# A change to a kernel

A Trainium2 kernel in raw Bass. Each change is traced through the code before it is run; then its result is given, and at the end why.

## The inputs

From the reference program:

~~~python
kernel_name = 'mk_prb_d1_jaxref_r8_3a9162'
~~~

The reference program's inputs, by name, type and shape:

~~~text
L0_attn_x: float32 [8, 512, 128]
L0_attn_norm_w: float32 [128]
L0_attn_in_proj_w: float32 [512, 128]
L0_attn_conv_w: float32 [256, 1, 4]
L0_attn_conv_b: float32 [256]
L0_attn_x_proj_w: float32 [40, 256]
L0_attn_dt_proj_w: float32 [256, 8]
L0_attn_dt_proj_b: float32 [256]
L0_attn_A_log: float32 [256, 16]
L0_attn_D_param: float32 [256]
L0_attn_out_proj_w: float32 [128, 256]
L0_ffn_w_router: float32 [8, 128]
L0_ffn_w_gate: float32 [8, 128, 352]
L0_ffn_w_up: float32 [8, 128, 352]
L0_ffn_w_down: float32 [8, 352, 128]
~~~

## The kernel

This version passes the check below. Parts that the changes do not touch are left out, as marked.

~~~python
import numpy as np
import concourse.bass as bass
from concourse import mybir
from contextlib import ExitStack
FP32 = mybir.dt.float32
FP16 = mybir.dt.float16
ALU = mybir.AluOpType
ACT = mybir.ActivationFunctionType
AX = mybir.AxisListType
def build(nc, x, norm_w, w_in, conv_w, conv_b, x_proj, dt_proj, dt_b, a_log, d_par, w_out,
          w_router, w_gu, w_dn, ident, rank8, before, tri, lanes, lanes16, xn_rows, y_slots, b_rows, out):
    P = 128
    NB, T, H = 8, 512, 128
    TT = T // P
    NT = NB * TT
    NH = 2
    C = NH * P
    S = 16
    K = conv_w.shape[0]
    R = dt_proj.shape[0]
    E, F = w_gu.shape[0], w_gu.shape[2] // 2
    NF = 3
    FS = F // NF
    FW = F - (NF - 1) * FS
    FN = [FS] * (NF - 1) + [FW]
# ... lines 26 to 29 left out
    NW = 4
# ... lines 31 to 40 left out
    with ctx:
# ... lines 42 to 45 left out
        id_sb = sb("id_sb", [P, P])
# ... lines 47 to 58 left out
        wo_sb = sb("wo_sb", [P, NH, H])
        wr_sb = sb("wr_sb", [P, E])
        wgu_sb = [sb(f"wgu_sb{i}", [P, 2 * F]) for i in range(NW)]
        wd_sb = [sb(f"wd_sb{i}", [P, NF, H]) for i in range(NW)]
        x_sb = sb("x_sb", [P, NT, H])
        tmp = [sb(f"tmp{i}", [P, NT]) for i in range(2)]
        both = [sb(f"both{i}", [P, 2, NT]) for i in range(4)]
        mean = sb("mean", [P, NT])
        rstd, sxh = both[2][:, 0, :], both[2][:, 1, :]
        xn_all = sb("xn_all", [P, NT, H])
        xh_all = sb("xh_all", [P, NT, H])
# ... lines 70 to 81 left out
        p1 = sb("p1", [P, NT])
# ... lines 83 to 99 left out
        xs = [sb(f"xs{i}", [P, H]) for i in range(NXS)]
# ... lines 101 to 104 left out
        ys = [sb(f"ys{i}", [P, H]) for i in range(2)]
# ... lines 106 to 126 left out
        y_sb, y_end = by_time(g_sb), by_time(delta[0])
        b_ring = [xn_all[:, :, :].rearrange("p n h -> p (n h)")[:, i * CH * T:(i + 1) * CH * T].rearrange("p (s t) -> p s t", t=T)
                  for i in range(2)]
        c_ring = [xh_all[:, :, :].rearrange("p n h -> p (n h)")[:, i * CH * T:(i + 1) * CH * T].rearrange("p (s t) -> p s t", t=T)
                  for i in range(2)]
        win_sb = sp_e[:, 0, :]
        cw_sb = y_sb[:, :, :]
        part_of = lambda i: wgu_sb[i // 2][:, (i % 2) * NT * E:(i % 2 + 1) * NT * E].rearrange("p (n e) -> p n e", e=E)
        lg, key, oh1, oh2 = [part_of(i) for i in range(4)]
        rank = wgu_sb[2][:, 0:NT * E].rearrange("p (n e) -> p n e", e=E)
        count = wgu_sb[2][:, NT * E:NT * E + E]
        tkey = wgu_sb[0][0:1, 0:NJ * E].rearrange("p (j e) -> p j e", e=E)
        red4 = wgu_sb[1][:, 512:512 + NT * 4].rearrange("p (n e) -> p n e", e=4)
        red2 = wgu_sb[1][:, 640:640 + NT * 2].rearrange("p (n e) -> p n e", e=2)
        tred4 = wgu_sb[1][0:1, 0:NJ * 4].rearrange("p (j e) -> p j e", e=4)
        tred2 = wgu_sb[1][0:1, 288:288 + NJ * 2].rearrange("p (j e) -> p j e", e=2)
        lane128 = lanes16_sb[:, 0:P * NG8].rearrange("p (l n) -> p l n", n=NG8)
        lane72 = lanes16_sb[:, P * NG8:(P + NJ) * NG8].rearrange("p (l n) -> p l n", n=NG8)
        val = lanes16_sb[:, (P + NJ) * NG8:(P + NJ) * NG8 + NT]
        xh_flat = xhT[:, :, :].rearrange("p b t -> p (b t)")
        pair = lambda v: v.rearrange("p (c h) -> p c h", c=2)
        yg = [pair(xh_flat[:, i * 2 * T:(i + 1) * 2 * T]) for i in range(3)]
        yg += [u_sb[2][:, :, :]]
        assert NH * C == T and K == TT
        bank = [ctx.enter_context(nc.psum_tensor(f"bank{i}", [P, 512], FP32)) for i in range(8)]
        DBU = bank[0:2]
        XD = bank[5]
        HT = [bank[2 + q][:, :].rearrange("p (a c) -> p a c", a=2) for q in range(2)]
        YB = bank[2:4]
        FB = bank[4:6]
        GB, UB = bank[6], bank[7]
        DAB2, DAB3 = (bank[0], bank[1]), (bank[0], bank[1], bank[5])
        XHB, LGB, MAP = bank[6], bank[7], bank[6]
# ... lines 160 to 166 stand in the diff
                   v_out bc_mm bc_rdy z_mm z_rdy sp_exp sp_ln sp_rem sp_w sp_sum z_th delta_rdy du_rdy
                   dut_mm dut_rdy yb_mm g_rdy o_mm o_rdy o_out""".split()
        s = {k: sem(k) for k in names}
        def wait(eng, name, val):
            if val > 0:
                eng.wait_ge(s[name], val)
        SLOTS = [(1, k) for k in range(4, S)] + [(b, k) for b in (2, 3, 4) for k in range(S)] + [(5, k) for k in range(12)]
        assert len(SLOTS) == NJ
        TILE = {b * S + k: j for j, (b, k) in enumerate(SLOTS)}
        def tile(g):
            return TILE.get(g)
        HOT_STEP = {12: (0, 1), 13: (2, 3), 14: (4, 5), 15: (6, 7)}
        MAP_STEP = {13: (0, 1), 14: (2, 3), 15: (4, 5)}
        LOGITS_AT = {0: (1, 2), 1: (3,), 2: (4,), 3: (5,), 5: (6,), 6: (7,)}
        LATE_ROWS = {0: (24, 28), 4: (28, 32)}
        def b_turn(k):
            return {0: 4, 2: 5, 3: 6, 5: 7}.get(k)
        BY_PE = [k for k in range(1, S)] + [6 * S + k for k in (3, 5, 6, 7, 9, 11, 12, 13, 15)] + [7 * S + k for k in range(2, S)]
        BY_POOL = [n for n in range(S, NB * S) if n not in BY_PE]
        IN_SBUF = [0] + BY_PE[:-(S - 2)] + [7 * S + 1] + BY_PE[-(S - 2):]
        def turned_before(n):
            return sum(m < n for m in BY_PE)
        def pooled_before(n):
            return sum(m < n for m in BY_POOL)
        def da_of(n):
            return da[IN_SBUF.index(n) % ND]
        GATHER = {5: {14: (0,), 15: (1,)},
                  6: {2: (2, 3), 4: (4, 5), 5: (6,), 6: (7,), 8: (8,), 10: (9,), 11: (10,), 12: (11,), 14: (12,)},
# ... lines 195 to 213 stand in the diff
            return list(z_step(b)).index(k)
        def bank_of(b, m):
            return DAB2[m % 2] if 0 < b < 6 else DAB3[m % 3]
        def freed(b, m):
            if 0 < b < 6:
                return 2 * S * b + m - 1
            if m >= 3:
                return 2 * S * b + m - 2
            return 0 if b == 0 else 2 * S * (b - 1) + (2 * S - 1, 2 * S, 2 * S - 2 if b == 7 else 0)[m]
        own = [delta[1][:, 0:2, :], du[1][:, 0:2, :], g_sb[:, 0:2, :], u_sb[2][:, 0:2, :]]
        def turned(b):
            return b in (0, NB - 2, NB - 1)
        block = ctx.enter_context(nc.Block())
        x_v = x.rearrange("(n p) h -> p n h", p=P)
        out_v = out.rearrange("(n p) h -> p n h", p=P)
        FIRST, REST = 16 * 3, 16 * 11
        XP = ((0, 4), (4, 12), (12, 22), (22, 32))
        @block.sync
        def _(sp):
            for i, (n0, n1) in enumerate(XP):
                if i == 1:
                    sp.wait_ge(s["in_first"], FIRST)
                sp.dma_start(x_sb[:, n0:n1, :], x_v[:, n0:n1, :]).then_inc(s[f"in_x{i}"], 16)
            for dst, src_of in ((dtw_sb, dt_proj), (wr_sb[:, :], w_router), (xp_sb[:, :, :], x_proj),
                                (a_sb[:, :, :], a_log), (rank_sb[:, :], rank8), (before_sb[:, :], before), (tri_sb[:, :, :], tri),
                                (lanes_sb[:, :], lanes), (lanes16_sb[:, :], lanes16), (d_sb[:, :], d_par), (wo_sb[:, :, :], w_out)):
                sp.dma_start(dst, src_of).then_inc(s["in_rest"], 16)
            def rows_kept(b):
                sp.wait_ge(s["xn_w"], b * TT + TT)
                sp.dma_start(xn_rows[bass.ds(b * T, T), :].rearrange("(n p) h -> p n h", p=P),
                             xn_all[:, b * TT:(b + 1) * TT, :]).then_inc(s["xn_out"], 16)
            def store(j):
                wait(sp, "ys_rdy", j + 1)
# ... lines 247 to 309 left out
            sp.wait_ge(s["xn_out"], 16 * NB)
# ... lines 311 to 320 left out
            for b in range(NB - 1):
                sp.wait_ge(s["comb"], b + 1)
# ... lines 323 to 331 left out
        def correct(eng, ops, b, hf):
            eng.wait_ge(s["sp_corr"], b)
# ... lines 334 to 355 left out
        def _(act):
            for dst, src_of in ((win_sb[:, :], w_in), (nw_sb[:, :], norm_w), (id_sb[:, :], ident)):
# ... lines 358 to 360 left out
            def root(n, sl):
                act.wait_ge(s["st"], n)
                nc.scalar.activation(both[1][:, :, sl], both[0][:, :, sl], ACT.Sqrt).then_inc(s["rms_rt"], 1)
# ... lines 364 to 377 left out
            def decay(n):
                b, k = n // S, n % S
                i = IN_SBUF.index(n)
                for hf in range(NH):
                    if i >= ND:
                        act.wait_ge(s["h_rdy"], 2 * IN_SBUF[i - ND] + hf + 1)
                    if k == 0:
                        act.wait_ge(s["delta_rdy"], 2 * b + hf + 1)
                    nc.scalar.activation(da_of(n)[:, hf, :], delta[b % 2][:, hf, :], ACT.Exp,
                                         scale=a_sb[:, hf, k:k + 1]).then_inc(s["da_rdy"], 1)
# ... lines 388 to 397 left out
            def scaled(n):
                b, k = n // S, n % S
                q = b % 2
                if n == 1:
                    act.wait_ge(s["dut_rdy"], 2)
                elif n - 2 in BY_PE:
                    act.wait_ge(s["dbu_rdy"], 2 * turned_before(n - 1))
                else:
                    act.wait_ge(s["h_rdy"], 2 * (n - 1))
                    if b:
                        act.wait_ge(s["dut_rdy"], 2 * (b - 4))
                for t in range(TT):
                    last = nc.scalar.activation(dbuT[k % 2][:, t, :], duT[:, t, :], ACT.Copy,
                                                scale=bc_sb[q][:, t, k:k + 1])
                last.then_inc(s["dbuT_a"], 1)
            def input_turned(i):
                for c in range(2):
                    act.wait_ge(s["dut_mm"], 2 * i + c + 1)
                    at = bank[2 + c] if i == 0 else FB[1 - c]
                    nc.scalar.activation(duT[:, 2 * c:2 * c + 2, :], at[:, :].rearrange("p (a c) -> p a c", a=2),
                                         ACT.Copy).then_inc(s["dut_rdy"], 1)
            def step0(k):
                if 0 < k < S - 1:
                    scaled(k + 1)
                if k in z_step(0):
                    z_gate(0, k)
                if k + 2 < S:
                    decay(k + 2)
# ... lines 426 to 440 left out
                    logarithm(1)
                    ranks_out()
                if k == 9:
                    spread_choices()
                if k in (11, 14):
                    half_tanh(2, k // 14)
            def step(b, k):
                g = b * S + k
                prev, here, nxt, nn = tile(g - 1), tile(g), tile(g + 1), tile(g + 2)
                more = b < NB - 1
                if b < 6:
                    decay_bank(g, 1)
                elif b == 6:
                    if k == 0:
                        decay_bank(g, 1)
                        y_evac(b - 1)
                        input_turned(1)
                    if k + 1 < S and g + 1 not in BY_PE:
                        decay_bank(g + 1, 0)
                elif k == 0:
                    decay(g + 1)
                if k == 0 and b != 6:
                    y_evac(b - 1)
                if b == NB - 1 and k == TURNED + 2:
                    y_evac(b)
                if b == 7:
                    if k + 2 < S:
                        decay(g + 2)
                    if k == 0:
                        input_turned(2)
                    elif k + 1 < S:
                        scaled(g + 1)
                if prev is not None:
# ... lines 474 to 481 stand in the diff
                    decay_bank(g + 1, 1)
                elif b == 6 and k + 1 == S:
                    decay_bank(g + 1, 0)
                    decay_bank(g + 1, 1)
                if nxt is not None:
# ... lines 487 to 495 stand in the diff
                    weighted(n)
            def early(b, k):
                if k == ROWS_AT[b] + 1:
                    rows(b + 1)
                if k in STEPS_AT[b]:
                    magnitudes(b + 1, STEPS_AT[b].index(k))
                if k == LOG_AT[b]:
                    logarithm(b + 1)
                if k in (11, 14) and b + 2 < NB:
                    half_tanh(b + 2, k // 14)
            def weighted(n):
                act.wait_ge(s[f"gat{n % NG}"], 32 * (n // NG + 1))
                at = yg[n // TT % 4]
                v = at[:, 0, (n % TT) * H:(n % TT + 1) * H]
                nc.scalar.activation(v, v, ACT.Copy, scale=p1[:, n:n + 1]).then_inc(s["yg_a"], 1)
            def late(b, k):
                if k in STEPS_AT[b]:
                    vanishing(b + 1, STEPS_AT[b].index(k))
                if k == STEPS_AT[b][1] + 1:
                    rounded(b + 1)
                if k == LOG_AT[b] - (1 if b == 6 else 3):
                    corrected(b + 1)
                if k == COLS_AT.get(b):
                    columns(b + 1)
            def z_gate(b, k):
                i, hf = z_turn(b, k), z_step(b)[k]
                if i == 0:
                    wait(act, "g_rdy", 2 * b)
                act.wait_ge(s["z_mm"], 2 * b + i + 1)
                nc.scalar.activation(zs_sb[:, hf, :], z_bank(b)[:, :], ACT.Tanh, scale=0.5).then_inc(s["z_th"], 1)
            def y_evac(b):
                last = (b + 1) * S if b < NB - 1 else (NB - 1) * S + TURNED + 1
                for i in range(2):
                    wait(act, "acc_mm", 2 * last - 1 + i)
                    at = y_sb if b < NB - 1 else y_end
                    nc.scalar.activation(at[:, 2 * i:2 * i + 2, :], HT[i], ACT.Copy).then_inc(s["y_out"], 1)
# ... lines 532 to 535 left out
            def gate_out(j):
                act.wait_ge(s["g_mm"], j + 1)
                wait(act, "ga_rdy", j)
                nc.scalar.activation(th[:, :], GB[0:FW, 0:NF * P], ACT.Tanh, scale=0.5).then_inc(s["th_rdy"], 1)
            def out_out(j):
                wait(act, "dn_mm", j + 1)
                wait(act, f"ys_out{j % 2}", 16 * (j // 2))
                nc.scalar.activation(ys[j % 2][:, :], XD[:, P:P + H], ACT.Copy).then_inc(s["ys_rdy"], 1)
# ... lines 544 to 549 left out
            def half_tanh(c, hf):
# ... lines 551 to 554 left out
                at = u_sb[c % 3][:, hf, :]
                nc.scalar.activation(at, FB[0][:, :], ACT.Tanh, scale=0.5,
                                     bias=cbh_sb[:, hf:hf + 1]).then_inc(s["x_th"], 1)
                act.wait_ge(s["x_th"], 2 * (c - 1) + hf + 1)
                nc.scalar.activation(at, at, ACT.Identity, scale=0.5, bias=sign_sb[:, 2:3]).then_inc(s["x_half"], 1)
# ... lines 560 to 563 left out
            def magnitudes(c, hf):
# ... lines 565 to 567 left out
                at = FB[0 if c else hf]
                if c:
                    nc.scalar.activation(sp_m[:, hf, :], at[:, :], ACT.Relu, bias=dtb_sb[:, hf:hf + 1])
                nc.scalar.activation(sp_y[:, hf, :], at[:, :], ACT.Abs, bias=dtb_sb[:, hf:hf + 1]).then_inc(s["v_out"], 1)
# ... lines 572 to 577 left out
            def corrected(c):
                act.wait_ge(s["sp_w"], c)
                nc.scalar.activation(sp_e[:, :, :], sp_d[:, :, :], ACT.Identity, bias=sign_sb[:, 1:2]).then_inc(s["sp_corr"], 1)
            def logarithm(c):
                act.wait_ge(s["sp_corr"], c)
# ... lines 583 to 594 left out
            nc.scalar.activation(a_sb[:, :, :], a_sb[:, :, :], ACT.Exp).then_inc(s["a_ready"], 1)
# ... lines 596 to 602 left out
            act.wait_ge(s["a_ready"], 1)
            nc.scalar.activation(a_sb[:, :, :], a_sb[:, :, :], ACT.Copy, scale=-1.0).then_inc(s["a_ready"], 1)
# ... lines 605 to 608 left out
            act.wait_ge(s["a_ready"], 2)
            decay(0)
            decay(1)
            input_turned(0)
            scaled(1)
# ... lines 614 to 620 left out
        def _(pool):
# ... lines 622 to 638 left out
            def normal(n0, n1):
                for n in range(n0, n1):
                    nc.gpsimd.tensor_scalar(xn_all[:, n, :], x_sb[:, n, :], mean[:, n:n + 1], rstd[:, n:n + 1],
                                            ALU.subtract, ALU.mult).then_inc(s["xn_w"], 1)
            pool.wait_ge(s["st"], ST_NORM)
            normal(0, TT)
            pool.wait_ge(s["st"], 2 * ST_NORM)
# ... lines 646 to 648 left out
            for hf in range(NH):
                nc.gpsimd.tensor_scalar(dd_sb[:, hf, :], id_sb[:, :], d_sb[:, hf:hf + 1], 1.0, ALU.mult, ALU.mult).then_inc(s["dd_rdy"], 1)
            for b in range(NB):
                pool.wait_ge(s["xh_w"], b * TT + TT)
                pool.wait_ge(s["xn_w"], b * TT + TT)
# ... lines 654 to 707 left out
            def scaled(n):
                b, k = n // S, n % S
                if k == 0:
                    pool.wait_ge(s["du_rdy"], 2 * b + 2)
                c = k // CH
                if k % CH == 0 or n - 1 not in BY_POOL:
                    pool.wait_ge(s[f"b_in{c % 2}"], 16 * ((b - 1) * 2 + c // 2 + 1))
                pool.wait_ge(s["h_rdy"], 2 * (n - 1))
                for hf in range(NH):
                    nc.gpsimd.tensor_tensor(dbu[k % 2][:, hf, :], du[b % 2][:, hf, :], b_ring[c % 2][:, k % CH, :],
                                            ALU.mult).then_inc(s["dbu_p"], 1)
            def step(b, k):
                g = b * S + k
                if g + 1 in BY_POOL:
                    scaled(g + 1)
                j = tile(g)
                if j is not None and j + NXS - 1 < NJ:
                    load(j + NXS - 1)
                if b < NB - 1:
                    front(b + 1, (b + 1) % 2, k)
            def front(b, q, k):
                if k in RAISE_AT[b - 1]:
                    raise_sum(pool, nc.gpsimd, b, RAISE_AT[b - 1].index(k))
                if k in CORRECT_AT[b - 1]:
                    correct(pool, nc.gpsimd, b, CORRECT_AT[b - 1].index(k))
                if k in DELTA_AT[b - 1]:
                    softplus(pool, nc.gpsimd, b, q, (DELTA_AT[b - 1].index(k),))
                if k in SCALE_AT[b - 1]:
                    input_scale(pool, nc.gpsimd, b, q, (SCALE_AT[b - 1].index(k),))
            def gather(n):
                group = n // TT
                if n % TT == 0 and group >= 4:
                    pool.wait_ge(s["comb_mm"], group - 3)
                for c in range(2):
                    nc.gpsimd.indirect_dma_start(yg[group % 4][:, c, (n % TT) * H:(n % TT + 1) * H], None, y_slots,
                                                 bass.IndirectOffsetOnAxis(ap=slot[:, c, n:n + 1], axis=0)).then_inc(s[f"gat{n % NG}"], 16)
            def weighted(n):
# ... lines 745 to 750 stand in the diff
                for n in GATHER.get(b, {}).get(k, ()):
                    gather(n)
                for n in AT_POOL.get(b * S + k, ()):
                    weighted(n)
            pool.wait_ge(s["dbu_rdy"], 2 * (S - 2))
            scaled(S)
            def first_loads(k):
                if k == 1:
                    pool.wait_ge(s["xn_out"], 16 * NB)
                    pool.wait_ge(s["src_rdy"], 1)
                    load(0)
                load(k)
            for b in range(1, NB):
                for k in range(S):
                    step(b, k)
                    if b == 1 and 1 <= k < NXS - 1:
                        first_loads(k)
                    if b == 5 and k == min(GATHER[5]):
                        wait(pool, "ys_out0", 16 * NJ // 2)
                        wait(pool, "ys_out1", 16 * NJ // 2)
                        wait(pool, "z_rdy", 2 * (b + 1))
                    if b in GATHER:
                        gathers(b, k)
        @block.vector
        def _(dve):
            cnt = [0]
            def st(ins):
                cnt[0] += 1
                ins.then_inc(s["st"], 1)
                dve.wait_ge(s["st"], cnt[0])
            def stats(i):
                dve.wait_ge(s[f"in_x{i}"], 16)
                for n in range(*XP[i]):
                    nc.vector.bn_stats(stat[:, n, :], x_sb[:, n, :]).then_inc(s["stats_bn"], 1)
            def norms(n0, n1, roots):
                sl = slice(n0, n1)
# ... lines 787 to 790 left out
                dve.wait_ge(s["stats_bn"], n1)
                st(nc.vector.tensor_tensor(a, me, mo, ALU.subtract))
                st(nc.vector.tensor_tensor(var, stat[:, sl, 2], stat[:, sl, 5], ALU.add))
                st(nc.vector.scalar_tensor_tensor(a, a, 0.25, a, ALU.mult, ALU.mult))
                st(nc.vector.scalar_tensor_tensor(var, var, 1.0 / H, a, ALU.mult, ALU.add))
                st(nc.vector.tensor_scalar(both[0][:, 0, sl], var, LN_EPS, None, ALU.add))
                st(nc.vector.tensor_scalar(both[0][:, 1, sl], var, 1.0 + RMS_EPS, LN_EPS * RMS_EPS, ALU.mult, ALU.add))
                assert cnt[0] == begun + ST_ROOT
                st(nc.vector.tensor_tensor(mean[:, sl], me, mo, ALU.add))
                st(nc.vector.tensor_scalar(mean[:, sl], mean[:, sl], 0.5, None, ALU.mult))
                dve.wait_ge(s["rms_rt"], roots)
                st(nc.vector.reciprocal(inv, root))
                st(nc.vector.tensor_tensor(b, inv, inv, ALU.mult))
                st(nc.vector.tensor_tensor(b, b, under, ALU.mult))
                st(nc.vector.tensor_scalar(b, b, -0.5, 1.5, ALU.mult, ALU.add))
                st(nc.vector.tensor_tensor(inv, inv, b, ALU.mult))
                assert cnt[0] == begun + ST_NORM
            def rows_normed(n0, n1):
                for n in range(n0, n1):
                    nc.vector.tensor_scalar(xh_all[:, n, :], x_sb[:, n, :], mean[:, n:n + 1], sxh[:, n:n + 1],
                                            ALU.subtract, ALU.mult).then_inc(s["xh_w"], 1)
            def choices():
# ... lines 813 to 816 left out
                st(nc.vector.tensor_copy(lg, LGB[:, 0:NT * E].rearrange("p (n e) -> p n e", e=E)))
                for m, oh in ((m1, oh1), (m2, oh2)):
                    st(nc.vector.tensor_reduce(m[:, :], lg, AX.X, ALU.max))
                    st(nc.vector.tensor_tensor(key, lg, bcast(m), ALU.is_equal))
                    st(nc.vector.tensor_tensor(key, key, ranks, ALU.mult))
                    st(nc.vector.tensor_reduce(kk[:, :], key, AX.X, ALU.max))
                    last = nc.vector.tensor_tensor(oh, bcast(kk), ranks, ALU.is_equal)
                    if m is m1:
                        st(last)
                        st(nc.vector.scalar_tensor_tensor(lg, oh, -3.0e38, lg, ALU.mult, ALU.add))
                last.then_inc(s["oh_out"], 1)
            def weights():
                dve.wait_ge(s["exp_rt"], 1)
                st(nc.vector.tensor_scalar(p1[:, :], p2[:, :], 1.0, None, ALU.add))
                st(nc.vector.reciprocal(p1[:, :], p1[:, :]))
                st(nc.vector.tensor_tensor(p2[:, :], p2[:, :], p1[:, :], ALU.mult))
                st(nc.vector.tensor_scalar(p1[:, :], p1[:, :], 0.5, None, ALU.mult))
                st(nc.vector.tensor_scalar(p2[:, :], p2[:, :], 0.5, None, ALU.mult))
            def one_hots(g):
                n0, v0, i = g * NG8, g % (NT // NG8) * NG8, g % NSLOT
# ... lines 837 to 841 left out
                nc.vector.tensor_tensor(lo_oh[i][:, :, :], lane128, spread(lo16[:, n0:n0 + NG8], P), ALU.is_equal).then_inc(s["lo_rdy"], 1)
                nc.vector.tensor_tensor(hi_val[i][:, :, :], lane72, spread(hi16[:, n0:n0 + NG8], NJ), ALU.is_equal).then_inc(s["hi_set"], 1)
# ... lines 844 to 855 left out
            def scan(b, k, hf):
                n = b * S + k
                at = bank_of(b, 2 * k + hf)[:, :]
                dve.wait_ge(s["da_rdy"], 2 * n + hf + 1)
                if n in BY_PE:
                    dve.wait_ge(s["dbu_rdy"], 2 * turned_before(n) + hf + 1)
                    inp = at
# ... lines 863 to 872 left out
                nc.vector.tensor_tensor_scan(at, da_of(n)[:, hf, :] if n in IN_SBUF else at, inp, 0.0,
# ... lines 874 to 887 left out
                nc.vector.tensor_tensor(h_sb[k % 2][:, hf, :], bank_of(b, 2 * k + hf)[:, :], row, ALU.mult).then_inc(s["p_rdy"], 1)
# ... lines 889 to 894 left out
            def unit(c, hf):
                dve.wait_ge(s["x_half"], 2 * (c - 1) + hf + 1)
                at = u_sb[c % 3][:, hf, :]
                nc.vector.scalar_tensor_tensor(at, FB[0][:, :], cb_sb[:, hf:hf + 1], at,
                                               ALU.add, ALU.mult).then_inc(s["u_rdy"], 1)
            def store(b, at):
                wait(dve, "o_mm", b + 1)
                a_b = acc[:, bass.ds(b * TT, TT), :]
                nc.vector.tensor_tensor(a_b, at[:, :].rearrange("p (t c) -> p t c", t=TT), a_b,
                                        ALU.add).then_inc(s["o_rdy"], 1)
            def first_product(j):
                dve.wait_ge(s["th_rdy"], j + 1)
                wait(dve, "hid_rdy", j)
                nc.vector.scalar_tensor_tensor(ga[:, :], th[:, :], 1.0, GB[0:FW, 0:NF * P], ALU.add, ALU.mult).then_inc(s["ga_rdy"], 1)
            def second_product(j):
# ... lines 910 to 912 left out
                nc.vector.tensor_tensor(hid[j % 2][:, :], ga[:, :], UB[0:FW, 0:NF * P], ALU.mult).then_inc(s["hid_rdy"], 1)
            def combine(b):
                dve.wait_ge(s["comb_mm"], b + 1)
# ... lines 916 to 918 left out
                nc.vector.tensor_tensor(a_b, (GB, UB)[b % 2][:, :].rearrange("p (t c) -> p t c", t=TT), a_b,
                                        ALU.add).then_inc(s["comb"], 1)
            def step0(k):
# ... lines 922 to 927 left out
                if k == 5:
                    st(nc.vector.reciprocal(irms[:, :], sxh))
                    st(nc.vector.tensor_tensor(irms[:, :], irms[:, :], rstd, ALU.mult))
# ... lines 931 to 936 left out
                if k in z_step(0):
                    z_gate(0, k)
# ... lines 939 to 942 left out
            def step(b, k):
# ... lines 944 to 961 left out
                if k in z_step(b):
                    z_gate(b, k)
                if k in (11, 14) and b + 2 < NB:
                    unit(b + 2, k // 14)
                if b * S + k - 1 in SUM_AT:
                    combine(SUM_AT[b * S + k - 1])
            def z_gate(b, k):
                i, hf = z_turn(b, k), z_step(b)[k]
                dve.wait_ge(s["z_th"], 2 * b + i + 1)
                nc.vector.scalar_tensor_tensor(zs_sb[:, hf, :], zs_sb[:, hf, :], 1.0, z_bank(b)[:, :], ALU.add,
                                               ALU.mult).then_inc(s["z_rdy"], 1)
# ... lines 973 to 1020 left out
            dve.wait_ge(s["comb"], NB)
            for i in range(2):
                wait(dve, "o_mm", b + 1 + i)
                a_b = acc[:, b * TT + 2 * i:b * TT + 2 * i + 2, :]
                nc.vector.tensor_tensor(a_b, (GB, UB)[i][:, 0:2 * H].rearrange("p (t c) -> p t c", t=2), a_b,
                                        ALU.add).then_inc(s["o_rdy"], 1)
        @block.tensor
        def _(pe):
            MM = nc.tensor.matmul
            wk_flat = wk_sb[:, :, :].rearrange("p k c -> p (k c)")
            def keep(at, start=True):
                MM(at, id_sb[:, :], wk_flat[:, 0:at.shape[1]], start=start, stop=True, skip_group_check=True)
            def xh_turn(b):
                if b > 0:
                    pe.wait_ge(s["xhT_c"], b)
                for t in range(TT):
                    pe.wait_ge(s["xh_w"], b * TT + t + 1)
                    last = nc.tensor.transpose(XHB[:, t * P:(t + 1) * P], xh_all[:, b * TT + t, :], id_sb[:, :])
                last.then_inc(s["xh_pe"], 1)
            def logits(b):
                pe.wait_ge(s["xhT_c"], b + 1)
                for t in range(TT):
                    MM(LGB[:, (b * TT + t) * E:(b * TT + t + 1) * E], xhT[:, b, K - 1 + t * P:K - 1 + (t + 1) * P], wr_sb[:, :],
                       start=True, stop=True).then_inc(s["lgmm"], 1)
            def totals():
                pe.wait_ge(s["sel_rdy"], 1)
                pe.wait_ge(s["ones"], 1)
                for i in range(2):
                    last = MM(LGB[:, i:i + 1], sel_v[:, i * P:(i + 1) * P], one_sb[:, :], start=True, stop=True)
                last.then_inc(s["tot_mm"], 1)
            def ranking():
                pe.wait_ge(s["tot_out"], 1)
                col = lambda i: totc[:, i:i + 1].to_broadcast([P, P])
                MM(LGB[:, 0:NT * E], before_sb[:, :], sel_v, start=True, stop=False)
                for i in range(2):
                    MM(LGB[:, 0:NT * E], col(i), tri_sb[:, i, 0:NT * E], start=False, stop=(i == 1))
                for i in range(2):
                    last = MM(LGB[:, NT * E:NT * E + E], col(i), tri_sb[:, i, NT * E:], start=(i == 0), stop=(i == 1))
                last.then_inc(s["rk_mm"], 1)
            def inverse(g):
                pe.wait_ge(s["lo_rdy"], g + 1)
                pe.wait_ge(s["hi_rdy"], g + 1)
                for i in range(NG8):
                    MM(MAP[:, 0:NJ], lo_oh[g % NSLOT][:, :, i], hi_val[g % NSLOT][:, :, i], start=(g == 0 and i == 0),
                       stop=(g == 7 and i == NG8 - 1)).then_inc(s["map_mm"], 1)
            sel_v = sel[:, :, :].rearrange("p n e -> p (n e)")
            def dbu_turn(b, k, halves=(0, 1)):
                n = b * S + k
                pe.wait_ge(s["dbuT_a"], turned_before(n) + 1)
                for hf in halves:
                    wait(pe, "p_rdy", freed(b, 2 * k + hf))
                    at = bank_of(b, 2 * k + hf)
                    for t in range(TT):
                        last = nc.tensor.transpose(at[:, t * P:(t + 1) * P], dbuT[k % 2][:, t, hf * P:(hf + 1) * P], id_sb[:, :])
                    last.then_inc(s["dbu_rdy"], 1)
            def input_turn(b, q):
# ... lines 1077 to 1085 left out
                for i in range(2):
                    for t in (2 * i, 2 * i + 1):
                        for hf in range(NH):
                            at = FB[1 - i] if b else bank[2 + i]
                            last = nc.tensor.transpose(at[:, (t % 2) * C + hf * P:(t % 2) * C + (hf + 1) * P],
                                                       du[q][:, hf, t * P:(t + 1) * P], id_sb[:, :])
                    last.then_inc(s["dut_mm"], 1)
            def accumulate(n):
                b, k = n // S, n % S
                if b == NB - 1 and k > TURNED:
                    for hf in range(NH):
                        wait(pe, "p_rdy", 2 * n + hf + 1)
                        MM(YB[hf][:, :], id_sb[:, :], h_sb[k % 2][:, hf, :], start=False, stop=(k == S - 1),
# ... lines 1099 to 1103 left out
                for i in range(2):
                    for t in (2 * i, 2 * i + 1):
                        for hf in range(NH):
                            last = MM(HT[i][:, t % 2, hf * P:(hf + 1) * P], h_sb[k % 2][:, hf, t * P:(t + 1) * P], id_sb[:, :],
                                      is_transpose=True, start=(k == 0 and t % 2 == 0 and hf == 0), stop=(k == S - 1),
                                      skip_group_check=True)
                    last.then_inc(s["acc_mm"], 1)
            def skip(b, banks=(0, 1)):
                if b == 0:
                    pe.wait_ge(s["dd_rdy"], NH)
                for i in banks:
                    for t in (2 * i, 2 * i + 1):
                        for hf in range(NH):
                            last = MM(HT[i][:, t % 2, hf * P:(hf + 1) * P], u_sb[b % 3][:, hf, t * P:(t + 1) * P], dd_sb[:, hf, :],
                                      start=False, stop=False, skip_group_check=True)
            def conv(c, hf, taps):
                at = FB[hf if c == 0 else 0]
# ... lines 1121 to 1131 left out
                for tap in taps:
                    if c == 0 and hf == 0:
                        pe.wait_ge(s["w_scaled"], 1 + K - tap)
                    last = MM(at[:, :], wk_sb[:, tap, hf * P:(hf + 1) * P], xhT[:, c, tap:tap + T],
                              start=(tap == taps[0] if c == 0 else tap == 0), stop=(tap == taps[-1] if c == 0 else tap == K - 1))
                    if tap == (0 if c == 0 else K - 1):
                        last.then_inc(s["xc_mm"], 1)
            def rows(c):
# ... lines 1140 to 1146 left out
                for hf in range(NH):
                    last = MM(FB[0][0:2 * S + R, :], xp_sb[:, hf, :], u_sb[c % 3][:, hf, :], start=(hf == 0), stop=(hf == 1))
                last.then_inc(s["br_mm"], 1)
            def steps_mm(c, hf):
                pe.wait_ge(s["bct_rdy"], c + 1)
                if c and hf:
                    pe.wait_ge(s["v_out"], 2 * c + 1)
                MM(FB[0 if c else hf][:, :], dtw_sb[:, hf * P:(hf + 1) * P], bct_full[2 * S:2 * S + R, :],
                   start=True, stop=True).then_inc(s["v_mm"], 1)
            def columns(c):
                pe.wait_ge(s["bct_rdy"], c + 1)
                pe.wait_ge(s["v_out"], 2 * c + 2)
                if c == 0:
                    pe.wait_ge(s["sp_relu"], 2)
                elif c == 6:
                    pe.wait_ge(s["ys_rdy"], NJ)
                elif c:
                    pe.wait_ge(s["o_rdy"], c - 1)
                for t in range(TT):
                    last = nc.tensor.transpose(FB[c in (0, 6)][:, t * P:(t + 1) * P], bct_full[:, t * P:(t + 1) * P], id_sb[:, :])
                last.then_inc(s["bc_mm"], 1)
            def z_mm(b, k):
                i, hf = z_turn(b, k + 1), z_step(b)[k + 1]
                if i:
                    pe.wait_ge(s["z_rdy"], 2 * b + 1)
                else:
                    if b == 0:
                        pe.wait_ge(s["rk_out"], 1)
                    elif b < NB - 1:
                        pe.wait_ge(s["v_out"], 2 * b + 4)
                    else:
                        pe.wait_ge(s["dut_rdy"], 6)
                MM(z_bank(b)[:, :], wz_sb[:, hf * P:(hf + 1) * P], xhT[:, b, K - 1:], start=True,
                   stop=True).then_inc(s["z_mm"], 1)
            def y_turn(b):
                pe.wait_ge(s["y_out"], 2 * b + 2)
                at = y_sb if b < NB - 1 else y_end
                for hf in range(NH):
                    for t in range(TT):
# ... lines 1186 to 1198 stand in the diff
                    for hf in range(NH):
                        last = MM(at[:, t * H:(t + 1) * H], g_sb[:, hf, t * P:(t + 1) * P], wo_sb[:, hf, :],
                                  start=(hf == 0), stop=(hf == 1))
                last.then_inc(s["o_mm"], 1)
            def slots_turn(j):
                pe.wait_ge(s[f"xs_in{j % NXS}"], 16 * (j // NXS + 1))
                wait(pe, "xt_rdy", j)
                wait(pe, "ys_rdy", j - 2)
                if j == 0:
                    pe.wait_ge(s["p_rdy"], 2 * S - 2)
                nc.tensor.transpose(XD[:, 0:P], xs[j % NXS][:, :], id_sb[:, :]).then_inc(s["xt_mm"], 1)
            def down(j):
                wait(pe, "hid_rdy", j + 1)
                wait(pe, "ys_rdy", j)
                wait(pe, "xt_rdy", min(j + 3, NJ))
                for c in range(NF):
                    last = MM(XD[:, P:P + H], hid[j % 2][0:FN[c], c * P:(c + 1) * P], wd_sb[j % NW][0:FN[c], c, :], start=(c == 0), stop=(c == NF - 1))
                last.then_inc(s["dn_mm"], 1)
            def gate(j):
                pe.wait_ge(s["xt_rdy"], j + 1)
                pe.wait_ge(s[f"w_in{j % NW}"], 32 * (j // NW + 1))
                wait(pe, "ga_rdy", j)
                for c in range(NF):
                    last = MM(GB[0:FW, c * P:(c + 1) * P], wgu_sb[j % NW][:, c * FS:c * FS + FW], xT[j % 2][:, :], start=True, stop=True)
                last.then_inc(s["g_mm"], 1)
            def up(j):
                wait(pe, "hid_rdy", j)
                for c in range(NF):
                    last = MM(UB[0:FW, c * P:(c + 1) * P], wgu_sb[j % NW][:, F + c * FS:F + c * FS + FW], xT[j % 2][:, :], start=True, stop=True)
                last.then_inc(s["u_mm"], 1)
            def step0(k):
                if k > 0:
                    dbu_turn(0, k, (1,))
# ... lines 1232 to 1249 left out
                if k + 1 in z_step(0):
# ... lines 1251 to 1258 left out
                if k < 6:
                    keep(LGB[:, 2 * C - 2 * H + 2 * E:])
# ... lines 1261 to 1263 left out
            def step(b, k):
# ... lines 1265 to 1273 left out
                elif g in BY_PE:
                    dbu_turn(b, k, (1,))
                if prev is not None:
                    down(prev)
                if here is not None:
                    up(here)
                if b == NB - 1 and k == TURNED + 2:
                    y_turn(b)
                if k > 0:
                    accumulate(g - 1)
                if g + 1 in BY_PE:
                    dbu_turn(b, k + 1, (0,))
                if b >= NB - 2 and k in SKIPPED:
                    skip(b, (SKIPPED.index(k),))
                if nxt is not None:
                    gate(nxt)
                if nn is not None:
                    slots_turn(nn)
                if k == 0:
                    y_turn(b - 1)
                if b < NB - 1:
                    if k == ROWS_AT[b]:
                        rows(b + 1)
                    if k + 1 in STEPS_AT[b]:
                        steps_mm(b + 1, STEPS_AT[b].index(k + 1))
                    if b + 2 < NB and k in (9, 10):
                        conv(b + 2, 0, (2 * k - 18, 2 * k - 17))
                    if b + 2 < NB and k in (12, 13):
                        conv(b + 2, 1, (2 * k - 24, 2 * k - 23))
                    if k + 1 == COLS_AT.get(b):
                        columns(b + 1)
                    if b == 5 and k == S - 1:
                        input_turn(6, 0)
                if 0 < b < NB - 2 and k == LOG_AT[b]:
                    skip(b)
                if b == 1 and k < 4:
# ... lines 1310 to 1316 stand in the diff
                if k == PROJECT_AT[b]:
# ... lines 1318 to 1325 stand in the diff
            for i in range(3):
                MM(LGB[:, :], id_sb[:, :], win_sb[:, :], start=True, stop=True)
            xh_turn(0)
            pe.wait_ge(s["xhT_c"], 1)
            for hf in range(NH):
                conv(0, hf, range(K - 1, -1, -1))
            rows(0)
            xh_turn(1)
            for hf in range(NH):
                steps_mm(0, hf)
            xh_turn(2)
            MM(bank[0][:, :], id_sb[0:2 * S, 0:1].to_broadcast([2 * S, P]), bct_full[0:2 * S, :],
               start=True, stop=True).then_inc(s["row_mm"], 1)
            conv(1, 0, range(K))
            columns(0)
            logits(0)
            xh_turn(3)
            input_turn(0, 0)
            for k in range(S):
                step0(k)
            for b in range(1, NB):
                for k in range(S):
                    step(b, k)
            accumulate(NB * S - 1)
            pe.wait_ge(s["comb"], NB)
            for hf in range(NH):
                pe.wait_ge(s["g_rdy"], 2 * (NB - 1) + hf + 1)
                for i in range(2):
                    for t in (2 * i, 2 * i + 1):
                        last = MM((GB, UB)[i][:, (t % 2) * H:(t % 2 + 1) * H], g_sb[:, hf, t * P:(t + 1) * P], wo_sb[:, hf, :],
                                  start=(hf == 0 and t % 2 == 0), stop=(hf == NH - 1), skip_group_check=True)
                    if hf == NH - 1:
                        last.then_inc(s["o_mm"], 1)
_IN = ["x", "norm_w", "w_in", "conv_w", "conv_b", "x_proj", "dt_proj", "dt_b", "a_log", "d_par", "w_out",
       "w_router", "w_gu", "w_dn", "ident", "rank8", "before", "tri", "lanes", "lanes16"]
def kernel(L0_attn_x, L0_attn_norm_w, L0_attn_in_proj_w, L0_attn_conv_w, L0_attn_conv_b, L0_attn_x_proj_w,
# ... lines 1362 to 1401 left out
    for name in _IN:
        a = np.ascontiguousarray(arrays[name])
        sent[f"in_{name}"] = a
        args.append(nc.dram_tensor(f"in_{name}", a.shape, mybir.dt.from_np(a.dtype), kind="ExternalInput").ap())
# ... lines 1406 to 1412 left out
~~~

## The check

Each version is built for the chip and then run in the instruction-level simulator with its race detector on. The run must end, and the outputs must be finite and agree with the reference within bounds. A version can fail by a data race, a semaphore race, a deadlock, NaN or inf, wrong values, a read of memory that it has not written, or a refusal by the build. The simulator fills memory that was never written with NaN and refuses most reads of bytes that still belong to an earlier tile.

## Change 1, to the kernel above

~~~diff
--- before.py
+++ after.py
@@ -160,7 +160,7 @@
         z_bank = lambda b: FB[0] if b else UB
         names = """in_taps in_first in_late in_rest sp_relu sp_one c_own0 c_own1 c_own2 c_own3 in_x0 in_x1 in_x2 in_x3 w_in0 w_in1 w_in2 w_in3 w_scaled ones rk_mm xs_in0 xs_in1
                    xs_in2 xs_in3 xs_in4 xt_mm xt_rdy th_rdy ga_rdy hid_rdy dn_mm ys_rdy ys_out0 ys_out1 gat0
-                   gat1 gat2 gat3 gat4 gat5 gat6 gat7 gat8 gat9 gat10 gat11 gat12 gat13 gat14 gat15 yg_a yg_p comb_mm comb dbuT_a sp_corr a_ready stats_bn st rms_rt xn_w xn_out xh_w
+                   gat1 gat2 gat3 gat4 gat5 gat6 gat7 gat8 gat9 gat10 gat11 gat12 gat13 gat14 gat15 yg_a yg_p yg_q comb_mm comb dbuT_a sp_corr a_ready stats_bn st rms_rt xn_w xn_out xh_w
                    xh_pe xhT_c lgmm oh_out rt top_rdy sel_rdy tot_mm tot_out rk_out slot_rdy texp_rdy lohi_rdy lo_rdy hi_set hi_rdy map_mm src_rdy
                    exp_rt x_pad acc_w g_mm u_mm bct_rdy dbu_p row_mm dbu_0 b_st b_in0 b_in1 c_in0 c_in1
                    br_mm dbu_rdy da_rdy h_rdy p_rdy acc_mm y_out dd_rdy xc_mm x_th x_half u_rdy v_mm
@@ -195,19 +195,21 @@
                   7: {0: (13,), 1: (14, 15), 2: (16,), 3: (17, 18), 4: (19,), 5: (20, 21), 6: (22,), 7: (23, 24), 8: (25,),
                       9: (26, 27), 10: (28,), 11: (29, 30), 12: (31,)}}
         AT_ACT, AT_POOL = {}, {}
+        BY_ACT = 14
         for b0, at in GATHER.items():
             for k0, ns in at.items():
                 for n0 in ns:
-                    AT_ACT.setdefault(b0 * S + k0 + 2, []).append(n0)
+                    if n0 < BY_ACT:
+                        AT_ACT.setdefault(b0 * S + k0 + 2, []).append(n0)
                     AT_POOL.setdefault(b0 * S + k0 + 1, []).append(n0)
         SUM_AT = {b0 * S + k0: i for i, (b0, k0) in enumerate([(6, 6), (6, 10), (6, 14), (7, 4), (7, 8), (7, 10), (7, 12), (7, 15)])}
         ROWS_AT = {b: 1 if b == 6 else 0 for b in range(NB - 1)}
         STEPS_AT = {b: (4, 6) if b == 6 else (2, 3) for b in range(NB - 1)}
-        LOG_AT = {b: 9 if b == 6 else 8 for b in range(NB - 1)}
+        LOG_AT = {b: 12 if b == 6 else 8 for b in range(NB - 1)}
         PROJECT_AT = {b: 11 if b == 6 else 7 for b in range(1, NB)}
-        COLS_AT = {5: 15, 6: 14}
-        RAISE_AT, CORRECT_AT = ([{b: at[b == 6] for b in range(1, NB - 1)} for at in (((4, 5), (5, 7)), ((7, 8), (9, 10)))])
-        DELTA_AT, SCALE_AT = ([{b: at[b == 6] for b in range(1, NB - 1)} for at in (((10, 11), (11, 12)), ((12, 13), (13, 14)))])
+        COLS_AT = {5: 14, 6: 14}
+        RAISE_AT, CORRECT_AT = ([{b: at[b == 6] for b in range(1, NB - 1)} for at in (((4, 5), (5, 7)), ((7, 8), (11, 12)))])
+        DELTA_AT, SCALE_AT = ([{b: at[b == 6] for b in range(1, NB - 1)} for at in (((10, 11), (12, 13)), ((12, 13), (13, 14)))])
         def z_step(b):
             return {13: 1, 15: 0} if b == 0 else {8: 1, 10: 0} if b == 6 else {4: 1, 6: 0}
         def z_turn(b, k):
@@ -474,8 +476,13 @@
                     out_out(prev)
                 if more:
                     early(b, k)
-                if k in z_step(b):
+                if b != 6 and k in z_step(b):
                     z_gate(b, k)
+                if b == 6 and k + 1 in z_step(b):
+                    z_gate(b, k + 1)
+                if b == 6 and k + 2 < S and g + 2 in BY_PE:
+                    decay(g + 2)
+                    scaled(g + 2)
                 if b < 6:
                     decay_bank(g + 1, 0)
                 elif b == 6 and k + 1 < S and g + 1 not in BY_PE:
@@ -487,9 +494,6 @@
                     gate_out(nxt)
                 if nn is not None:
                     slots_out(nn)
-                if b == 6 and k + 2 < S and g + 2 in BY_PE:
-                    decay(g + 2)
-                    scaled(g + 2)
                 if more:
                     late(b, k)
                 for n in AT_ACT.get(g, ()):
@@ -745,6 +749,9 @@
                 pool.wait_ge(s[f"gat{n % NG}"], 32 * (n // NG + 1))
                 v = yg[n // TT % 4][:, 1, (n % TT) * H:(n % TT + 1) * H]
                 nc.gpsimd.tensor_scalar(v, v, p2[:, n:n + 1], 1.0, ALU.mult, ALU.mult).then_inc(s["yg_p"], 1)
+                if n >= BY_ACT:
+                    v = yg[n // TT % 4][:, 0, (n % TT) * H:(n % TT + 1) * H]
+                    nc.gpsimd.tensor_scalar(v, v, p1[:, n:n + 1], 1.0, ALU.mult, ALU.mult).then_inc(s["yg_q"], 1)
             def gathers(b, k):
                 if b == NB - 1 and GATHER[b].get(k):
                     pool.wait_ge(s["h_rdy"], 2 * (S * b + k) + 1)
@@ -1186,13 +1193,16 @@
                         last = MM(YB[hf][:, t * P:(t + 1) * P], at[:, t, hf * P:(hf + 1) * P], id_sb[:, :], is_transpose=True,
                                   start=(t == 0), stop=(b < NB - 1), skip_group_check=True)
                     last.then_inc(s["yb_mm"], 1)
-            def gathered(b):
-                pe.wait_ge(s["yg_a"], TT * (b + 1))
-                pe.wait_ge(s["yg_p"], TT * (b + 1))
-                wait(pe, "comb", b - 1)
-                for c in range(2):
-                    last = MM((GB, UB)[b % 2][:, :], id_sb[:, :], yg[b % 4][:, c, :], start=(c == 0), stop=(c == 1))
-                last.then_inc(s["comb_mm"], 1)
+            def gathered(b, c):
+                if c == 1:
+                    pe.wait_ge(s["yg_p"], TT * (b + 1))
+                    wait(pe, "comb", b - 1)
+                else:
+                    pe.wait_ge(s["yg_a"], min(TT * (b + 1), BY_ACT))
+                    wait(pe, "yg_q", TT * (b + 1) - BY_ACT)
+                last = MM((GB, UB)[b % 2][:, :], id_sb[:, :], yg[b % 4][:, c, :], start=(c == 1), stop=(c == 0))
+                if c == 0:
+                    last.then_inc(s["comb_mm"], 1)
             def project(b, at):
                 pe.wait_ge(s["g_rdy"], 2 * b + 2)
                 for t in range(TT):
@@ -1310,7 +1320,7 @@
                     keep(UB[:, :])
                 if b > 5 or b == 5 and k >= 12:
                     i = sum(m < g for m in SUM_AT)
-                    if i < NB:
+                    if i < NB and k < S - 1 and g not in SUM_AT:
                         wait(pe, "ga_rdy", NJ)
                         wait(pe, "comb", i - 1)
                         keep((GB, UB)[i % 2][:, 0:256 if g + 1 in BY_PE else 512])
@@ -1318,8 +1328,10 @@
                     pe.wait_ge(s["w_scaled"], 7)
                     pe.wait_ge(s["z_rdy"], 2 * b + 2)
                     project(b - 1, FB[0])
+                if g + 1 in SUM_AT:
+                    gathered(SUM_AT[g + 1], 1)
                 if g in SUM_AT:
-                    gathered(SUM_AT[g])
+                    gathered(SUM_AT[g], 0)
                 if k + 1 in z_step(b):
                     z_mm(b, k)
             pe.wait_ge(s["in_first"], FIRST)
~~~

### Trace

1. The hunks in order.
   - A semaphore `yg_q` is added.
   - `BY_ACT = 14` limits `AT_ACT` to n < 14. `AT_POOL` still takes all n.
   - `LOG_AT[6]` goes 9→12, `COLS_AT[5]` 15→14, `CORRECT_AT[6]` (9,10)→(11,12), and `DELTA_AT[6]` (11,12)→(12,13).
   - ACT `step`, b = 6: `z_gate` moves one step earlier, and `decay(g + 2)`/`scaled(g + 2)` move ahead of `decay_bank(g + 1, ...)`.
   - Pool `weighted` also scales half 0 by `p1` for n ≥ 14.
   - `gathered` splits into c = 1 at g+1 in `SUM_AT` and c = 0 at g, on GB or UB.
   - `keep` on GB/UB is skipped at k = 15 and at g in `SUM_AT`.

2. Counts of `yg_a`, `yg_p` and `yg_q`. ACT weights n = 0..13, so `yg_a` ends at 14. Pool gives `yg_p` 32 and `yg_q` 18 (n = 14..31). For group 0, c = 0 waits `yg_a` 4 and no `yg_q`, since 4-14 is negative. Group 3 waits `yg_a` min(16,14) = 14 and `yg_q` 2, which are n = 14 and 15. Group 7 waits `yg_a` 14 and `yg_q` 18. Each is reached exactly, and each semaphore has one incrementing engine.

3. Is the new Pool instruction legal and ordered? It reads and writes SBUF only, in the same form as the line above it. Both gathers of n are covered by `gat{n % NG}` at `32 * (n // NG + 1)`. Its other operand is `p1`. In `weights()` the last write of `p1` (times 0.5) goes through `st`, which waits, before the last write of `p2`. Whatever orders Pool after that write also orders `p1`.

4. Can a gather overwrite `yg` before PE has read it? Group 4 waits `comb_mm` 1. That increment sits on the c = 0 matmul, now issued second. The Trainium skill's TensorE page says matmuls start and complete in program order, so the c = 1 read is finished too. The in-place Pool write is read only after `yg_q`.

5. Does anything touch the bank between the halves? c = 1 has start=True at PE step (6,5), and c = 0 has start=False at (6,6).
   - At (6,5), `keep(GB)` comes before `gathered(0, 1)`.
   - At (6,6), `keep` is excluded by `g not in SUM_AT`.
   - For i = 3, c = 1 is at (7,3) and c = 0 at (7,4), again with no keep at (7,4).
   - For i = 7, keep(UB) at (7,14) comes first, then c = 1; (7,15) has no keep.
   - Between them come `dbu_turn` (banks 0, 1, 5), `accumulate` (2, 3) and `z_mm` (4). `gate` and `up` end by (5,11).
   
   The has_written bits of that bank therefore survive, and c = 0 accumulates as the PSUM page describes.

6. Is the bank free when c = 1 starts? `wait(pe, "comb", b - 1)` sits in the c = 1 branch, so combine(b-2), the previous reader of this parity, has ended. `keep` has the same wait with i-1. For GB's first use, `keep` also waits `ga_rdy` NJ. UB's last product reader is covered by `down`'s wait on `hid_rdy` NJ. Combine(b-1) may run, but on the other bank.

7. Does the earlier c = 1 wait on `yg_p` close a cycle?
   - Group 0: n = 3 is weighted at Pool (6,3); PE needs it at (6,5).
   - Group 1: Pool (6,7), PE (6,9).
   - Group 2: n = 11 is gathered at (6,12) and weighted at Pool (6,13); PE needs it at the end of (6,13). This is the tight one.
   - Group 3: Pool (7,2), PE (7,3). Pool there needs scan (7,2) half 0 and `comb_mm` 1.
   - Groups 4 to 7: Pool (7,5), (7,8), (7,10), (7,13); PE (7,7), (7,9), (7,11), (7,14).
   
   Gather 28 at (7,10) needs `comb_mm` 4, from PE (7,4).

8. Group 2 followed out. Pool (6,13) first does `scaled((6,14))`, needing `h_rdy` 218, the scans through (6,12). Scan (6,12) needs PE's turn from steps 11 and 12 and ACT's decay from step 10. Pool then does softplus half 1 and `input_scale` half 0, needing ACT's `logarithm(7)` at (6,12). That in turn needs `corrected(7)` at `LOG_AT - 1` = 11. ACT at 11 waits, in `scaled((6,13))`, for the turns through (6,11), issued at the start of PE (6,11). Nothing printed in this chain needs the end of PE (6,13).

9. Softplus order in b = 6. `rounded` stays at 7, `corrected` is at ACT 11, and Pool `correct` at 11 and 12 waits `sp_corr` 7. `logarithm` is at ACT 12, and softplus is at Pool 12 (after `correct` half 1) and 13. Scale stays at 13 and 14, after the matching delta half. On ACT, delta of block 7 is first read by `decay_bank` at (6,15), later than Pool 13. The bodies of `softplus` and `raise_sum` are left out. `skip` at `LOG_AT[b]` runs only for b < 6, so it is unaffected.

10. ACT `z_gate` for b = 6 now runs in steps 7 and 9.
    - At 7 it waits `z_mm` 13, from the end of PE step 7. PE 7 needs `dbuT_a` for (6,7), from ACT 5, and the product of (6,6), whose decay was at ACT 4. No later ACT work is needed.
    - At 9 it waits `z_mm` 14, behind `z_rdy` 13 from DVE step 8. Scan (6,8) uses banks filled by ACT step 7, after that step's z_gate, which does not depend on DVE 8.
    - PE 9 also holds `gathered(1, 1)`, needing Pool (6,7) only.
    - The `g_rdy` 12 wait at ACT 7 depends on DVE's gate step for block 5, in omitted lines. `y_turn(5)` is at PE (6,0), so a late position is unlikely but not shown.

11. Moved `decay`/`scaled`. `scaled((6,3))` waits the scans through (6,1), and (6,6) through (6,4). (6,12) waits through (6,10), whose `decay_bank` calls were issued in ACT step 9. So waiting before `decay_bank(g + 1, ...)` is harmless: every required scan is g or older. `decay(g + 2)` waits on an `IN_SBUF` entry ND back. For (6,13) with ND 2 that is (6,11), and larger ND is older. `dbuT` parity slots keep their own waits.

12. `COLS_AT[5] = 14`. PE `columns(6)` runs at the end of (5,13) into bank 5 after `ys_rdy` NJ. The last tile sits at (5,11), and `out_out` runs at ACT (5,12). ACT evacuates at `late(5, 14)`. Bank 5 is next written by `input_turn(6, 0)` at (5,15), now a step further away. `conv(7, 1)` at 12 and 13 uses bank 4. `bc_sb[0]` was last used by block 0.

13. Weighing: counts, bank ownership and accumulation order all close. The riskiest new access is the split accumulation in GB/UB, closed by `g not in SUM_AT` on the keep, with `wait(pe, "comb", b - 1)` before c = 1. What remains is a deadlock through omitted lines: block 5's gate on DVE, or the softplus helpers. The forecast is that the version passes.

Verdict before the run: it passes the check (chance of passing: 86 in 100).

### Result

The version failed with a data race.

~~~text
PsumBankConflict: PSUM bank conflict (core 0): Activation WRITE(bank5) and the earlier DVE WRITE(bank5) both use PSUM bank 5, partitions 0-31, and nothing orders them: the earlier instruction is DVE instruction #729 and engine Activation is only synchronized with DVE instructions through #726.
Prior Instruction I-6703 : DVE TensorScalarPtr wait:S[dbu_p]>=166 out=[dt.float32@bank5_set:[[512, 128], [1, 512]]] in=[dt.float32@bank5_set:[[512, 128], [1, 512]], 0, dt.float32@dbu0_set+512:[[1024, 128], [1, 512]]] op0=AluOpType.mult reverse0=False op1=AluOpType.add reverse1=False apply_transpose=False is_tensor_scalar_addr=False is_scalar_tensor_tensor=True is_tensor_tensor_scan=True negate_second_output=False  update:S[h_rdy]++1
Current Instruction I-3270 : ACT Activation wait:S[p_rdy]>=195 out=[dt.float32@bank5_set:[[512, 128], [1, 512]]] in=[dt.float32@delta0_set+512:[[1024, 128], [1, 512]], 0, dt.float32@a_sb_set+18:[[32, 128], [1, 1]], 0] func=ActivationFunctionType.Exp  update:S[da_rdy]++1
~~~

## Trying a fix

The Activation write waits `p_rdy` 195, reads `a_sb` column 18 and `delta0` half 1: `decay_bank` of (6,2), half 1, n = 98, into bank 5. The DVE write waits `dbu_p` 166, which is 2*82 + 2: that same n's scan, half 1. It ran before its own decay. `scan` waits `da_rdy` 198, but the increment carries no n. At ACT (6,1) the moved `decay(g + 2)` adds two for n = 99 before `decay_bank(g + 1, 1)`, so 198 arrives early. The same slip recurs before (6,4), (6,8), (6,10) and (6,14). A repair must issue decays in scan order. Moving only `decay(g + 2)` behind both `decay_bank` branches cures all five; `scaled(g + 2)` counts on `dbuT_a` and stays early.

~~~diff
--- before.py
+++ after.py
@@ -482,5 +482,4 @@
                     z_gate(b, k + 1)
                 if b == 6 and k + 2 < S and g + 2 in BY_PE:
-                    decay(g + 2)
                     scaled(g + 2)
                 if b < 6:
@@ -491,4 +490,6 @@
                     decay_bank(g + 1, 0)
                     decay_bank(g + 1, 1)
+                if b == 6 and k + 2 < S and g + 2 in BY_PE:
+                    decay(g + 2)
                 if nxt is not None:
                     gate_out(nxt)
~~~

`da_rdy` again rises as n, half 0, then half 1, so each scan counts its own decay. No total changes. `scaled(g + 2)` still waits before `decay_bank(g + 1, 1)`, but, beside the `dut_rdy` 4 that ACT itself raised at (6,0), only for scans through g or turns through g, which need no later decay, so no cycle is seen. The remaining risk is a second fault in the softplus or gate helpers whose lines are left out, hidden by this early stop. Chance of passing: 85 in 100.

The patched version passed the check.

The run confirms that placing `decay(g + 2)` behind both `decay_bank` branches cures the fault: the patched version passed the check, though it was not run on a chip. No wait is added and no total changes. Issuing the decays in scan order is one repair and not the only one, as the try's "must" says: a semaphore of its own for the moved decays, waited on by their scans and with the counts of `da_rdy` adapted, would also tie each scan to its own write. Given up is the early place of `decay(g + 2)` in block 6; the earlier `z_gate` and `scaled(g + 2)` and the rest of the change remain. No other printed place needs mending. No run tested any of the remaining hunks alone.

## Why change 1 failed

A counting semaphore names no writer: `dve.wait_ge(s["da_rdy"], 2 * n + hf + 1)` in `scan` is sound only while ACT increments in the order of n and half. Before the change, `decay(g + 2)` stood behind both `decay_bank` calls.

A chip would be harmed (not run). The wait really is met by another write, so the scan can use stale decay factors. The PSUM page adds that ACT and DVE on one bank and quadrant at once raise a collision and corrupt data.

The trace in hindsight. Step 11 went wrong. It visited the moved `decay(g + 2)`/`scaled(g + 2)` and asked only whether their own waits could block: "So waiting before `decay_bank(g + 1, ...)` is harmless". It never asked whom their increments release. `decay` ends in `.then_inc(s["da_rdy"], 1)`, so writing out the counts 197, 198 and 199 for ACT step (6,1) would have shown (6,3) counted before (6,2) half 1.

Step 2 recounted only the `yg` semaphores, although the diff also reordered increments of `da_rdy`.

Step 10 has a smaller slip: for (6,8), half 0 is filled before that step's `z_gate`; only half 1 comes after it. Its conclusion there is unaffected. Step 13 carried the omission forward: its "counts, bank ownership and accumulation order all close" did not hold for `da_rdy` and bank 5. The deadlock it feared did not appear in the run of the patched version.

To carry over. When a change reorders instructions on one engine that increment a shared counting semaphore, list the increments in their new order and check that each absolute wait is still met by the write it stands for, not only that no wait blocks.
